# A change to a kernel

A Trainium2 kernel in Tile. Each change is traced through the code before it is run; then its result is given, and at the end why.

## The inputs

From the reference program:

~~~python
kernel_name = 'mk_conv_seq_d4_conv_nhwc256_5b2b37'
~~~

The reference program's inputs, by name, type and shape:

~~~text
x: float32 [4, 64, 256, 256]
L0_conv_z: float32 [1, 256, 33]
L0_conv_Xw1: float32 [33, 64]
L0_conv_Xb1: float32 [64]
L0_conv_Xw2: float32 [64, 64]
L0_conv_Xb2: float32 [64]
L0_conv_Xw3: float32 [64, 64]
L0_conv_Xb3: float32 [64]
L0_conv_Xwo: float32 [64, 64]
L0_conv_Xfreq: float32 [1, 64]
L0_conv_Yw1: float32 [33, 64]
L0_conv_Yb1: float32 [64]
L0_conv_Yw2: float32 [64, 64]
L0_conv_Yb2: float32 [64]
L0_conv_Yw3: float32 [64, 64]
L0_conv_Yb3: float32 [64]
L0_conv_Ywo: float32 [64, 64]
L0_conv_Yfreq: float32 [1, 64]
L0_conv_bias: float32 [64]
L1_conv_v: float32 [2, 1, 1, 256, 256]
L1_conv_conv_w: float32 [2, 64, 64]
L1_conv_tau: float32 [2, 1, 1, 256, 256]
L2_conv_z: float32 [1, 256, 33]
L2_conv_Xw1: float32 [33, 64]
L2_conv_Xb1: float32 [64]
L2_conv_Xw2: float32 [64, 64]
L2_conv_Xb2: float32 [64]
L2_conv_Xw3: float32 [64, 64]
L2_conv_Xb3: float32 [64]
L2_conv_Xwo: float32 [64, 64]
L2_conv_Xfreq: float32 [1, 64]
L2_conv_Yw1: float32 [33, 64]
L2_conv_Yb1: float32 [64]
L2_conv_Yw2: float32 [64, 64]
L2_conv_Yb2: float32 [64]
L2_conv_Yw3: float32 [64, 64]
L2_conv_Yb3: float32 [64]
L2_conv_Ywo: float32 [64, 64]
L2_conv_Yfreq: float32 [1, 64]
L2_conv_bias: float32 [64]
L3_conv_z: float32 [1, 256, 33]
L3_conv_Xw1: float32 [33, 64]
L3_conv_Xb1: float32 [64]
L3_conv_Xw2: float32 [64, 64]
L3_conv_Xb2: float32 [64]
L3_conv_Xw3: float32 [64, 64]
L3_conv_Xb3: float32 [64]
L3_conv_Xwo: float32 [64, 64]
L3_conv_Xfreq: float32 [1, 64]
L3_conv_Yw1: float32 [33, 64]
L3_conv_Yb1: float32 [64]
L3_conv_Yw2: float32 [64, 64]
L3_conv_Yb2: float32 [64]
L3_conv_Yw3: float32 [64, 64]
L3_conv_Yb3: float32 [64]
L3_conv_Ywo: float32 [64, 64]
L3_conv_Yfreq: float32 [1, 64]
L3_conv_bias: float32 [64]
~~~

## The kernel

This version passes the check below.

~~~python
import math
from contextlib import ExitStack
import numpy as np
import concourse.bass as bass
import concourse.tile as tile
from concourse import mybir
from concourse._compat import with_exitstack
F32 = mybir.dt.float32
AF = mybir.ActivationFunctionType
ALU = mybir.AluOpType
PSUM = bass.MemoryType.PSUM
DRAM = bass.MemoryType.DRAM
P = 128
B, C, N = 4, 64, 256
HALF = N // 2
EMB, ORDER = 33, 64
CONV = ("L0_conv_", "L2_conv_", "L3_conv_")
NL = len(CONV)
PERIOD = N + P
REPEATS = 23
GROUPS = 2
NB = B // GROUPS
CI = 4 // NB
M = CI * NB
ROUNDS = C // CI
ROWS = 2 // NB
STEPS = C // ROWS
W = 2 * N
INV_2PI = float(np.float32(1.0 / (2.0 * math.pi)))
ROUND = 12582912.0
C1 = 6.28125
C2 = float(np.float32(round((2.0 * math.pi - C1) * 2**21) / 2**21))
C3 = float(np.float32(2.0 * math.pi - C1 - C2))
PI = float(np.nextafter(np.float32(math.pi), np.float32(0.0)))
@with_exitstack
def conv_haar_kernel(
    ctx: ExitStack, tc: tile.TileContext, x, zT, w1, wbd, cols, decay, bias, haarW, haarH, wcol, wrow, mixT, v, tau, out
):
    nc = tc.nc
    ctx.enter_context(tc.manual_schedule())
    const = ctx.enter_context(tc.tile_pool(name="const", bufs=1))
    dram = ctx.enter_context(tc.tile_pool(name="dram", bufs=1, space=DRAM))
    coef = [dram.tile([C, P, NB, 2, N], F32, tag=f"coef{g}", name=f"coef{g}") for g in range(GROUPS)]
    mixed = [dram.tile([C, P, NB, 2, N], F32, tag=f"mixed{g}", name=f"mixed{g}") for g in range(GROUPS)]
    filt = [dram.tile([P, REPEATS, PERIOD], F32, tag=f"filt{l}", name=f"filt{l}") for l in range(NL)]
    taus = dram.tile([P, 2, 2, N], F32, tag="taus", name="taus")
    def pool(name, bufs, **kw):
        return ctx.enter_context(tc.tile_pool(name=name, bufs=bufs, reuse_waits="tile", **kw))
    ac = pool("ac", 2)
    acps = pool("acps", 4, space=PSUM)
    def big(tag, name, bufs):
        return ac.tile([P, 2 * M, N], F32, tag=tag, name=name, bufs=bufs)
    def image(tag, name, bufs=5):
        return ac.tile([P, 2, N], F32, tag=tag, name=name, bufs=bufs)
    def bank(name):
        return acps.tile([P, 2, N], F32, tag="ps", name=name)
    def load_x(t):
        grp, c0 = t // ROUNDS, t % ROUNDS * CI
        xs = big("in", f"x_{t}", 3)
        for n in range(M):
            src = x[grp * NB + n % NB, c0 + n // NB].rearrange("(k p) j -> p k j", p=P)
            nc.sync.dma_start(xs[:, 2 * n : 2 * n + 2], src)
        return xs
    early = ctx.enter_context(ExitStack())
    mp = early.enter_context(tc.tile_pool(name="mlp", bufs=1))
    mps = early.enter_context(tc.tile_pool(name="mlp_ps", bufs=2, space=PSUM))
    def constant(name, src, shape):
        t = mp.tile(shape, F32, tag=name, name=f"{name}_sb")
        nc.sync.dma_start(t, src)
        return t
    z_sb = constant("z", zT, [EMB, NL, N])
    w1_sb = constant("w1", w1, [EMB, NL, P])
    cols_sb = constant("cols", cols, [P, NL, 4])
    wbd_sb = [constant("wbd0", wbd[:, 0], [P, 3, P])]
    decay_sb = constant("decay", decay, [P, N])
    def network(ls):
        n = len(ls)
        st = {}
        def part(name, width=N, bufs=1):
            return mp.tile([P, n, width], F32, tag=f"{name}{n}", name=f"{name}{ls[0]}", bufs=bufs)
        def layer(d):
            ps = mps.tile([P, n, N], F32, tag="ps", name=f"mlp_ps{ls[0]}{d}")
            u, k = part("u"), part("k")
            for e, l in enumerate(ls):
                if d == 0:
                    nc.tensor.matmul(ps[:, e, :], w1_sb[:, l, :], z_sb[:, l, :], start=True, stop=True)
                else:
                    nc.tensor.matmul(ps[:, e, :], wbd_sb[l][:, d - 1, :], st["h"][:, e, :], start=True, stop=True)
            for e, l in enumerate(ls):
                nc.vector.tensor_scalar(
                    u[:, e, :], ps[:, e, :], cols_sb[:, l, d : d + 1], cols_sb[:, l, 3:4], ALU.add, ALU.mult
                )
            nc.vector.tensor_scalar(k, u, INV_2PI, ROUND, ALU.mult, ALU.add)
            nc.vector.tensor_scalar(k, k, ROUND, None, ALU.subtract)
            for c in (C1, C2, C3):
                nc.vector.scalar_tensor_tensor(u, k, -c, u, ALU.mult, ALU.add)
            nc.vector.tensor_scalar(u, u, PI, -PI, ALU.min, ALU.max)
            st["h"] = part("h", bufs=2)
            nc.scalar.activation(st["h"], u, AF.Sin)
        def last():
            ps = mps.tile([P, n, N], F32, tag="ps", name=f"mlp_out{ls[0]}")
            for e, l in enumerate(ls):
                nc.tensor.matmul(ps[:, e, :], wbd_sb[l][:, 2, :], st["h"][:, e, :], start=True, stop=True)
            padded = part("padded", PERIOD)
            nc.vector.memset(padded, 0.0)
            for e, l in enumerate(ls):
                nc.vector.tensor_tensor(padded[:, e, :N], ps[:, e, :], decay_sb, ALU.mult)
                filters[l] = padded[:, e, :]
        return [lambda d=d: layer(d) for d in range(3)] + [last]
    filters = {}
    QUARTER = C // 4
    def spread(l, q):
        for w in range(2):
            s = slice(w * C + q * QUARTER, w * C + (q + 1) * QUARTER)
            nc.sync.dma_start(filt[l][s], filters[l][s].unsqueeze(1).to_broadcast([QUARTER, REPEATS, PERIOD]))
    def scale_tau():
        wrow_sb = constant("wrow", wrow.partition_broadcast(P), [P, N])
        tau_sb = constant("tau", tau.rearrange("p i h k -> p (i h) k"), [P, 4, N])
        nc.vector.tensor_tensor(tau_sb, tau_sb, wrow_sb.unsqueeze(1).to_broadcast([P, 4, N]), ALU.mult)
        nc.sync.dma_start(taus.rearrange("p i h k -> p (i h) k"), tau_sb)
    first_x = [load_x(0)]
    for p in network([0]):
        p()
    spread(0, 0)
    rest = [lambda q=q: spread(0, q) for q in range(1, 4)]
    rest.append(lambda: wbd_sb.extend(constant(f"wbd{l}", wbd[:, l], [P, 3, P]) for l in (1, 2)))
    rest += network([1, 2])
    rest += [lambda l=l, q=q: spread(l, q) for l in (1, 2) for q in range(4)]
    rest.append(scale_tau)
    haarW_sb = const.tile([P, P], F32, tag="haarW", name="haarW_sb")
    nc.sync.dma_start(haarW_sb, haarW)
    haarH_sb = const.tile([P, 2, P], F32, tag="haarH", name="haarH_sb")
    nc.sync.dma_start(haarH_sb, haarH)
    wcol_sb = const.tile([P, 2], F32, tag="wcol", name="wcol_sb")
    nc.sync.dma_start(wcol_sb, wcol)
    bias_sb = const.tile([P, NL * C], F32, tag="bias", name="bias_sb")
    nc.sync.dma_start(bias_sb, bias.partition_broadcast(P))
    mix_sb = const.tile([P, 2, P], F32, tag="mix", name="mix_sb")
    nc.gpsimd.memset(mix_sb, 0.0)
    for i in range(2):
        for g in range(2):
            s = slice(g * C, (g + 1) * C)
            nc.sync.dma_start(mix_sb[s, i, s], mixT[i])
    def load_toeplitz(l, t, bufs):
        tiles = []
        for e in range(CI):
            c = t % ROUNDS * CI + e
            tile_ = image("toep", f"toep{l}_{t}_{e}", bufs)
            for w in range(2):
                start = (w * C + c) * REPEATS * PERIOD
                src = bass.AP(filt[l].tensor, filt[l].offset + start, [[PERIOD - 8, 16], [PERIOD - 1, 8], [1, N]])
                nc.sync.dma_start(tile_[:, w, :], src)
            tiles.append(tile_)
        return tiles
    def toeplitz(ps, data, t, which):
        for m in range(2):
            cut = bass.ts(m, P)
            nc.tensor.matmul(ps[:, m, :], data[:, 0, cut], t[:, which, :], start=True, stop=False)
            nc.tensor.matmul(ps[:, m, HALF:], data[:, 1, cut], t[:, which, :HALF], start=False, stop=True)
    def forward_free(src, dst, name):
        cur, half = src, HALF
        split = lambda t: t.rearrange("p n (h m) -> p n h m", h=2)
        while half >= 1:
            pair = cur.rearrange("p n (t q) -> p n t q", q=2)
            even, odd = pair[:, :, :, 0], pair[:, :, :, 1]
            if half == 1:
                nc.gpsimd.tensor_tensor(dst[:, :, 0:1], even, odd, ALU.add)
                yield
                nc.gpsimd.tensor_tensor(dst[:, :, HALF : HALF + 1], even, odd, ALU.subtract)
            else:
                m = half // 2
                at = dst.rearrange("p n (h q) -> p n h q", h=2)[:, :, :, m : 2 * m]
                nc.gpsimd.tensor_tensor(at, split(even), split(odd), ALU.subtract)
                yield
                cur = ac.tile([P, 2 * M, half], F32, tag=f"h{half}", name=f"{name}{half}", bufs=1)
                nc.gpsimd.tensor_tensor(cur, even, odd, ALU.add)
            yield
            half //= 2
    def inverse_free(src, dst, name):
        halves = src.rearrange("p n (h q) -> p n h q", h=2)
        cur, half = None, 1
        while half < N:
            o = dst
            if half < HALF:
                o = ac.tile([P, 2 * M, 2 * half], F32, tag=f"h{2 * half}", name=f"{name}{2 * half}", bufs=1)
            if half == 1:
                s, d = src[:, :, 0:1], src[:, :, HALF : HALF + 1]
                even, odd = o[:, :, 0:1], o[:, :, 1:2]
            else:
                m = half // 2
                s, d = cur.rearrange("p n (h m) -> p n h m", h=2), halves[:, :, :, m : 2 * m]
                o2 = o.rearrange("p n (h m q) -> p n h m q", h=2, q=2)
                even, odd = o2[:, :, :, :, 0], o2[:, :, :, :, 1]
            nc.gpsimd.tensor_tensor(even, s, d, ALU.add)
            yield
            nc.gpsimd.tensor_tensor(odd, s, d, ALU.subtract)
            yield
            cur = o
            half *= 2
    def run(ops, count):
        for _ in range(count):
            next(ops, None)
    def phase_a():
        total = GROUPS * ROUNDS
        st = [dict() for _ in range(total + 1)]
        pieces = []
        def load(t):
            if t < total:
                st[t]["x"] = first_x[t] if t < len(first_x) else load_x(t)
                st[t]["toep"] = load_toeplitz(0, t, 4 * CI)
        def rows(t, n):
            s = st[t]
            ps = bank(f"a1ps{n}_{t}")
            toeplitz(ps, s["x"][:, 2 * n : 2 * n + 2], s["toep"][n // NB], 0)
            s["y", n] = image("t0", f"ay{n}_{t}")
            nc.scalar.copy(s["y", n], ps)
        def columns(t, n):
            s = st[t]
            c = t % ROUNDS * CI + n // NB
            if n == 0:
                s["x1"] = big("m0", f"x1_{t}", 2)
            ps = bank(f"a2ps{n}_{t}")
            toeplitz(ps, s["y", n], s["toep"][n // NB], 1)
            cut = slice(2 * n, 2 * n + 2)
            nc.vector.scalar_tensor_tensor(
                s["x1"][:, cut], s["x"][:, cut], bias_sb[:, c : c + 1], ps, ALU.mult, ALU.add
            )
            if n == M - 1:
                s["fw"] = big("m1", f"fw_{t}", 2)
                s["ops"] = forward_free(s["x1"], s["fw"], f"f{t}_")
        def product(t, j):
            s = st[t]
            n, m = j // 2 * 2, j % 2
            if j == 0:
                s["f"] = big("out", f"f_{t}", 2)
            ps = bank(f"a3ps{j}_{t}")
            for e in range(2):
                for k in range(2):
                    nc.tensor.matmul(
                        ps[:, e, bass.ts(k, P)],
                        s["fw"][:, 2 * (n + e) + k, bass.ts(m, P)],
                        haarH_sb[:, k, :],
                        start=True,
                        stop=True,
                    )
            f4 = s["f"].rearrange("p (n m) k -> p n m k", m=2)
            nc.scalar.activation(f4[:, n : n + 2, m, :], ps, AF.Copy, scale=wcol_sb[:, m : m + 1])
        def coarsest(t):
            pairs = st[t]["f"].rearrange("p n (h q) -> p n h q", h=2)[:, :, :, 0]
            sd = ac.tile([P, 2 * M, 2], F32, tag="sd", name=f"sd_{t}", bufs=2)
            nc.gpsimd.tensor_tensor(sd[:, :, 0], pairs[:, :, 0], pairs[:, :, 1], ALU.add)
            nc.gpsimd.tensor_tensor(sd[:, :, 1], pairs[:, :, 0], pairs[:, :, 1], ALU.subtract)
            nc.gpsimd.tensor_copy(pairs, sd)
        def store(t):
            grp, c0 = t // ROUNDS, t % ROUNDS * CI
            for e in range(CI):
                src = st[t]["f"][:, 2 * e * NB : 2 * (e + 1) * NB].rearrange("p (b h) k -> p b h k", h=2)
                nc.sync.dma_start(coef[grp][c0 + e], src)
            st[t].clear()
        def piece(t, j):
            now, last = t < total, t > 0
            if j == 0:
                if t == 0:
                    load(0)
                    load(1)
                load(t + 2)
            if j < M:
                if now:
                    rows(t, j)
                if last:
                    run(st[t - 1]["ops"], 2)
            elif j < 2 * M:
                if now:
                    columns(t, j - M)
                if j == M and t > 1:
                    coarsest(t - 2)
                if j == M + 2 and t > 1:
                    store(t - 2)
            else:
                if last:
                    product(t - 1, j - 2 * M)
                if now:
                    run(st[t]["ops"], 2)
        for t in range(total + 1):
            for j in range(3 * M):
                pieces.append(lambda t=t, j=j: piece(t, j))
        pieces.append(lambda: (coarsest(total - 1), store(total - 1)))
        return pieces
    def phase_b(grp):
        units = 2 * STEPS
        st = [dict() for _ in range(STEPS)]
        un = [dict() for _ in range(units)]
        pieces = []
        def load(s):
            if s >= STEPS:
                return
            d = st[s]
            r0 = s * ROWS
            d["f"] = bp.tile([P, ROWS, NB, W], F32, tag="ft", name=f"ft_{grp}_{s}", bufs=4)
            d["v"] = bp.tile([P, ROWS, 2, W], F32, tag="v", name=f"v_{grp}_{s}", bufs=3)
            d["tau"] = bp.tile([P, ROWS, 2, W], F32, tag="tau", name=f"tau_{grp}_{s}", bufs=3)
            for g in range(2):
                part = slice(g * C, (g + 1) * C)
                rows = slice(g * C + r0, g * C + r0 + ROWS)
                flat = lambda ap: ap.rearrange("r i h k -> (r i h k)").partition_broadcast(C)
                nc.sync.dma_start(
                    d["f"][part].rearrange("p r b w -> p (r b w)"),
                    coef[grp][:, rows].rearrange("c r b h k -> c (r b h k)"),
                )
                nc.sync.dma_start(d["v"][part].rearrange("p r i w -> p (r i w)"), flat(v[rows]))
                nc.sync.dma_start(d["tau"][part].rearrange("p r i w -> p (r i w)"), flat(taus[rows]))
        def data(t):
            return t.rearrange("p r b w -> p (r b) w")
        def weights(t, i):
            return t[:, :, i, :] if ROWS == 2 else t[:, 0, i : i + 1, :].to_broadcast([P, 2, W])
        def mix(u):
            f = data(st[u // 2]["f"])
            un[u]["f4"] = bps.tile([P, 2, W], F32, tag="f4", name=f"f4_{grp}_{u}")
            for j in range(2):
                nc.tensor.matmul(un[u]["f4"][:, j, :], mix_sb[:, u % 2, :], f[:, j, :], start=True, stop=True)
        def multiply(u):
            f4 = un[u]["f4"]
            nc.vector.tensor_tensor(f4, f4, weights(st[u // 2]["v"], u % 2), ALU.mult)
        def sign(u):
            un[u]["m"] = bp.tile([P, 2, W], F32, tag="m", name=f"m_{grp}_{u}", bufs=5)
            nc.scalar.activation(un[u]["m"], un[u]["f4"], AF.Sign)
        def magnitude(u):
            nc.scalar.activation(un[u]["f4"], un[u]["f4"], AF.Abs)
        def less(u):
            f4 = un[u]["f4"]
            nc.vector.tensor_tensor(f4, f4, weights(st[u // 2]["tau"], u % 2), ALU.subtract)
        def threshold(u):
            o = un[u]["f4"] if u % 4 == 3 else un[u]["m"]
            nc.vector.scalar_tensor_tensor(o, un[u]["f4"], 0.0, un[u]["m"], ALU.max, ALU.mult)
        def add(s, which):
            m0 = un[2 * s]["m"]
            if which == 0:
                nc.gpsimd.tensor_tensor(m0, m0, data(st[s]["f"]), ALU.add)
            else:
                st[s]["g"] = bp.tile([P, ROWS, NB, W], F32, tag="gt", name=f"gt_{grp}_{s}", bufs=3)
                if s % 2:
                    nc.vector.tensor_tensor(data(st[s]["g"]), m0, un[2 * s + 1]["f4"], ALU.add)
                else:
                    nc.gpsimd.tensor_tensor(data(st[s]["g"]), m0, un[2 * s + 1]["m"], ALU.add)
        def store(s):
            r0 = s * ROWS
            gt = st[s]["g"]
            if r0 == 0:
                top = gt[:C, 0].rearrange("p b (h k) -> p b h k", h=2)
                sd = bp.tile([C, NB, 2, N], F32, tag="sd", name=f"sd_{grp}", bufs=1)
                nc.vector.tensor_tensor(sd[:, :, 0, :], top[:, :, 0, :], top[:, :, 1, :], ALU.add)
                nc.vector.tensor_tensor(sd[:, :, 1, :], top[:, :, 0, :], top[:, :, 1, :], ALU.subtract)
                nc.vector.tensor_copy(top, sd)
            for g in range(2):
                part = slice(g * C, (g + 1) * C)
                rows = slice(g * C + r0, g * C + r0 + ROWS)
                nc.sync.dma_start(
                    mixed[grp][:, rows].rearrange("c r b h k -> c (r b h k)"), gt[part].rearrange("p r b w -> p (r b w)")
                )
            st[s].clear()
        def piece(u, j):
            s, i = divmod(u, 2)
            if j == 0:
                if u < units:
                    mix(u)
                if 0 < u <= units:
                    less(u - 1)
            elif j == 1:
                if u < units:
                    multiply(u)
                    sign(u)
                if 0 < u <= units:
                    threshold(u - 1)
                    add((u - 1) // 2, 1 - i)
                if i == 0 and s >= 2:
                    store(s - 2)
                    load(s + 2)
            elif u < units:
                magnitude(u)
        def start():
            for s in range(4):
                load(s)
        pieces.append(start)
        for u in range(units + 3):
            for j in range(3):
                pieces.append(lambda u=u, j=j: piece(u, j))
        return pieces
    def phase_c():
        total = GROUPS * ROUNDS
        st = [dict() for _ in range(total)]
        pieces = []
        def load(t):
            if t >= total:
                return
            grp, c0 = t // ROUNDS, t % ROUNDS * CI
            s = st[t]
            s["g"] = big("in", f"g_{t}", 3)
            for e in range(CI):
                dst = s["g"][:, 2 * e * NB : 2 * (e + 1) * NB].rearrange("p (b h) k -> p b h k", h=2)
                nc.sync.dma_start(dst, mixed[grp][c0 + e])
        def filters(t):
            if t < total:
                st[t]["toep"] = [load_toeplitz(l, t, 4 * CI) for l in (1, 2)]
        def sums(t):
            if t < total:
                s = st[t]
                s["ci"] = big("m0", f"ci_{t}", 2)
                s["ops"] = inverse_free(s["g"], s["ci"], f"i{t}_")
        def product(t, n):
            s = st[t]
            ps = bank(f"c1ps{n}_{t}")
            for m in range(2):
                for h in range(2):
                    nc.tensor.matmul(
                        ps[:, m, bass.ts(h, P)], s["ci"][:, 2 * n + h, bass.ts(m, P)], haarW_sb, start=True, stop=True
                    )
            s["y", n] = image("t0", f"cz{n}_{t}")
            nc.scalar.copy(s["y", n], ps)
        def rows(t, l, n):
            s = st[t]
            ps = bank(f"c{l}r{n}_{t}")
            toeplitz(ps, s["y", n], s["toep"][l - 1][n // NB], 0)
            s["half", n] = image("t1", f"ch{l}{n}_{t}")
            nc.scalar.copy(s["half", n], ps)
        def columns(t, l, n):
            s = st[t]
            at = l * C + t % ROUNDS * CI + n // NB
            ps = bank(f"c{l}c{n}_{t}")
            toeplitz(ps, s["half", n], s["toep"][l - 1][n // NB], 1)
            if l == 2:
                if n == 0:
                    s["o"] = big("out", f"o_{t}", 2)
                o = s["o"][:, 2 * n : 2 * n + 2]
            else:
                o = image("t2", f"cy{n}_{t}")
            nc.vector.scalar_tensor_tensor(o, s["y", n], bias_sb[:, at : at + 1], ps, ALU.mult, ALU.add)
            s["y", n] = o
        def store(t):
            grp, c0 = t // ROUNDS, t % ROUNDS * CI
            for n in range(M):
                dst = out[grp * NB + n % NB, c0 + n // NB].rearrange("(k p) j -> p k j", p=P)
                nc.sync.dma_start(dst, st[t]["o"][:, 2 * n : 2 * n + 2])
            st[t].clear()
        def piece(t, j):
            stage, n = divmod(j, M)
            if j == 0:
                if t == 0:
                    load(0)
                    load(1)
                    sums(0)
                    run(st[0]["ops"], 16)
                    filters(0)
                filters(t + 1)
                load(t + 2)
                sums(t + 1)
            if stage == 0:
                product(t, n)
            elif stage % 2:
                rows(t, 1 + stage // 2, n)
            else:
                columns(t, stage // 2, n)
            if j == M + 2 and t > 0:
                store(t - 1)
            if t + 1 < total:
                run(st[t + 1]["ops"], 1)
        for t in range(total):
            for j in range(5 * M):
                pieces.append(lambda t=t, j=j: piece(t, j))
        pieces.append(lambda: store(total - 1))
        return pieces
    def beside(main, side, lead, tail):
        done = 0
        for k, p in enumerate(main):
            p()
            want = len(side) * max(0, k + 1 - lead) // max(1, len(main) - lead - tail)
            for q in side[done:want]:
                q()
            done = max(done, want)
    a, c = phase_a(), phase_c()
    cut_a, cut_c = ROUNDS * 3 * M, ROUNDS * 5 * M
    beside(a[:cut_a], rest, 2, 3 * M)
    early.close()
    bp = pool("b", 2)
    bps = pool("bps", 2, space=PSUM)
    beside(a[cut_a:], phase_b(0), 5 * M, M)
    beside(c[:cut_c], phase_b(1), 2 * M, 10 * M)
    beside(c[cut_c:], [], 0, 0)
def _haar(n):
    m = np.eye(n)
    length = n
    while length > 1:
        e, o = m[:length:2].copy(), m[1:length:2].copy()
        m[: length // 2] = (e + o) * math.sqrt(0.5)
        m[length // 2 : length] = (e - o) * math.sqrt(0.5)
        length //= 2
    return m
def _order():
    at = np.zeros((2, HALF), np.int64)
    for h in range(2):
        at[h, 0] = h
        for q in range(1, HALF):
            m = 1 << (q.bit_length() - 1)
            at[h, q] = m + h * m + q
    return at.reshape(-1)
def _decay():
    t = np.linspace(0.0, 1.0, N, dtype=np.float32)[None, :]
    deltas = np.linspace(math.log(0.01) / 1.5, math.log(0.01) / 0.3, C, dtype=np.float32)[:, None]
    d = np.exp(-t * np.abs(deltas)).astype(np.float32)
    return np.concatenate([d, d / np.float32(2 * N)], axis=0)
def _blocks(a, b):
    m = np.zeros((2 * ORDER, 2 * ORDER), np.float32)
    m[:ORDER, :ORDER] = a
    m[ORDER:, ORDER:] = b
    return m
def kernel(**inputs):
    import concourse.bacc as bacc
    from concourse.bass_utils import run_bass_kernel_spmd
    a = {k: np.asarray(v) for k, v in inputs.items()}
    f = np.ascontiguousarray
    order = _order()
    full = _haar(N)
    w = np.abs(full).max(axis=1)
    v, tau = (
        a[f"L1_conv_{n}"].reshape(2, N, N).transpose(0, 2, 1)[:, order][:, :, order] for n in ("v", "tau")
    )
    by_row = lambda t: f(t.reshape(2, 2, P, N).transpose(2, 0, 1, 3))
    haarH = (w[:, None] * full)[order].reshape(2, P, 2, P)
    haarH = np.stack([haarH[k, :, k].T for k in range(2)], axis=1).astype(np.float32)
    haarH[:, :, 0] = np.abs(haarH[:, :, 0])
    haarW = _haar(P)
    haarW[0] *= math.sqrt(0.5)
    arrays = {
        "x": f(a["x"]),
        "zT": f(np.stack([a[p + "z"].reshape(N, EMB).T for p in CONV], axis=1)),
        "w1": f(np.stack([np.concatenate([a[p + "Xw1"], a[p + "Yw1"]], axis=1) for p in CONV], axis=1)),
        "wbd": f(
            np.stack(
                [np.stack([_blocks(a[p + "X" + w], a[p + "Y" + w]) for w in ("w2", "w3", "wo")], axis=1) for p in CONV],
                axis=1,
            )
        ),
        "cols": f(
            np.stack(
                [
                    np.stack(
                        [np.concatenate([a[p + s + n].reshape(-1) for s in "XY"]) for n in ("b1", "b2", "b3", "freq")],
                        axis=1,
                    )
                    for p in CONV
                ],
                axis=1,
            )
        ),
        "decay": _decay(),
        "bias": f(np.concatenate([a[p + "bias"] for p in CONV])),
        "haarW": haarW.astype(np.float32),
        "haarH": f(haarH),
        "wcol": f(w[order].reshape(2, P).T.astype(np.float32)),
        "wrow": f(w[order].astype(np.float32)),
        "mixT": f(a["L1_conv_conv_w"].transpose(0, 2, 1)),
        "v": by_row(v),
        "tau": by_row(tau),
    }
    nc = bacc.Bacc("TRN2", target_bir_lowering=False, num_devices=1)
    args = [
        nc.dram_tensor(f"in_{n}", m.shape, mybir.dt.from_np(m.dtype), kind="ExternalInput").ap()
        for n, m in arrays.items()
    ]
    args.append(nc.dram_tensor("out", (B, C, N, N), F32, kind="ExternalOutput").ap())
    with tile.TileContext(nc) as tc:
        conv_haar_kernel(tc, *args)
    r = run_bass_kernel_spmd(nc, [{f"in_{n}": m for n, m in arrays.items()}], core_ids=[0])
    return r.results[0]["out"]
~~~

## The check

Each version is built for the chip and then run in the instruction-level simulator with its race detector on. The run must end, and the outputs must be finite and agree with the reference within bounds. A version can fail by a data race, a semaphore race, a deadlock, NaN or inf, wrong values, a read of memory that it has not written, or a refusal by the build. The simulator fills memory that was never written with NaN and refuses most reads of bytes that still belong to an earlier tile. Tile gives a tile its slot at its first write; tiles of one tag take their slots in the order in which the code first writes them, while other ready work may be reordered; a deadlock over slots is found when the kernel is built. The race detector takes semaphore waits and drains, with what follows from them, as order. Queue order serves between TensorE's matmuls and transposes, except in the row-tile case below; on another engine it does not order a compute instruction's write after an earlier compute instruction's read, whatever the distance. It also counts as data races, when nothing orders them, two engines on one PSUM bank and 32-partition quadrant, reads included; two matmuls from different row tiles of one tiling mode into one bank and quadrant; and two Pool instructions in which different Q7 cores both read or both write the same 16 partitions, the cores being counted from each operand's start partition. A wait on an engine's compute instruction covers its earlier compute instructions. Most reads of SBUF or PSUM bytes last written under another tensor's name are refused, padding included.

## Change 1, to the kernel above

~~~diff
--- before.py
+++ after.py
@@ -34,7 +34,7 @@
 PI = float(np.nextafter(np.float32(math.pi), np.float32(0.0)))
 @with_exitstack
 def conv_haar_kernel(
-    ctx: ExitStack, tc: tile.TileContext, x, zT, w1, wbd, cols, decay, bias, haarW, haarH, wcol, wrow, mixT, v, tau, out
+    ctx: ExitStack, tc: tile.TileContext, x, zT, w1, wbd, cols, decay, bias, haarW, haarH, wcol, wrow, mixT, first, v, tau, out
 ):
     nc = tc.nc
     ctx.enter_context(tc.manual_schedule())
@@ -136,11 +136,9 @@
     bias_sb = const.tile([P, NL * C], F32, tag="bias", name="bias_sb")
     nc.sync.dma_start(bias_sb, bias.partition_broadcast(P))
     mix_sb = const.tile([P, 2, P], F32, tag="mix", name="mix_sb")
-    nc.gpsimd.memset(mix_sb, 0.0)
-    for i in range(2):
-        for g in range(2):
-            s = slice(g * C, (g + 1) * C)
-            nc.sync.dma_start(mix_sb[s, i, s], mixT[i])
+    nc.sync.dma_start(mix_sb, mixT)
+    first_sb = const.tile([P, 2], F32, tag="first", name="first_sb")
+    nc.sync.dma_start(first_sb, first)
     def load_toeplitz(l, t, bufs):
         tiles = []
         for e in range(CI):
@@ -299,16 +297,14 @@
             d["f"] = bp.tile([P, ROWS, NB, W], F32, tag="ft", name=f"ft_{grp}_{s}", bufs=4)
             d["v"] = bp.tile([P, ROWS, 2, W], F32, tag="v", name=f"v_{grp}_{s}", bufs=3)
             d["tau"] = bp.tile([P, ROWS, 2, W], F32, tag="tau", name=f"tau_{grp}_{s}", bufs=3)
-            for g in range(2):
-                part = slice(g * C, (g + 1) * C)
-                rows = slice(g * C + r0, g * C + r0 + ROWS)
-                flat = lambda ap: ap.rearrange("r i h k -> (r i h k)").partition_broadcast(C)
-                nc.sync.dma_start(
-                    d["f"][part].rearrange("p r b w -> p (r b w)"),
-                    coef[grp][:, rows].rearrange("c r b h k -> c (r b h k)"),
-                )
-                nc.sync.dma_start(d["v"][part].rearrange("p r i w -> p (r i w)"), flat(v[rows]))
-                nc.sync.dma_start(d["tau"][part].rearrange("p r i w -> p (r i w)"), flat(taus[rows]))
+            nc.sync.dma_start(d["f"].rearrange("p r b w -> p (r b w)"), rows_of(coef[grp], r0))
+            for name, src in (("v", v), ("tau", taus)):
+                flat = bass.AP(src.tensor, src.offset + r0 * 2 * W, [[0, C], [C * 2 * W, 2], [1, ROWS * 2 * W]])
+                nc.sync.dma_start(d[name].rearrange("p r i w -> p (r i w)"), flat)
+        def rows_of(ap, r0):
+            return ap.rearrange("c (g r) b h k -> c g r (b h k)", g=2)[:, :, r0 : r0 + ROWS].rearrange(
+                "c g r e -> c g (r e)"
+            )
         def data(t):
             return t.rearrange("p r b w -> p (r b) w")
         def weights(t, i):
@@ -346,17 +342,13 @@
             r0 = s * ROWS
             gt = st[s]["g"]
             if r0 == 0:
-                top = gt[:C, 0].rearrange("p b (h k) -> p b h k", h=2)
-                sd = bp.tile([C, NB, 2, N], F32, tag="sd", name=f"sd_{grp}", bufs=1)
-                nc.vector.tensor_tensor(sd[:, :, 0, :], top[:, :, 0, :], top[:, :, 1, :], ALU.add)
-                nc.vector.tensor_tensor(sd[:, :, 1, :], top[:, :, 0, :], top[:, :, 1, :], ALU.subtract)
-                nc.vector.tensor_copy(top, sd)
-            for g in range(2):
-                part = slice(g * C, (g + 1) * C)
-                rows = slice(g * C + r0, g * C + r0 + ROWS)
-                nc.sync.dma_start(
-                    mixed[grp][:, rows].rearrange("c r b h k -> c (r b h k)"), gt[part].rearrange("p r b w -> p (r b w)")
-                )
+                top, low = (gt[:, 0].rearrange("p b (h k) -> p b h k", h=2)[:, :, h, :] for h in range(2))
+                d = bp.tile([P, NB, N], F32, tag="sd", name=f"sd_{grp}", bufs=1)
+                one, sign_ = first_sb[:, 0:1], first_sb[:, 1:2]
+                nc.vector.tensor_scalar(d, top, one, None, ALU.mult)
+                nc.vector.scalar_tensor_tensor(top, low, one, top, ALU.mult, ALU.add)
+                nc.vector.scalar_tensor_tensor(low, low, sign_, d, ALU.mult, ALU.add)
+            nc.sync.dma_start(rows_of(mixed[grp], r0), gt.rearrange("p r b w -> p (r b w)"))
             st[s].clear()
         def piece(u, j):
             s, i = divmod(u, 2)
@@ -365,13 +357,12 @@
                     mix(u)
                 if 0 < u <= units:
                     less(u - 1)
+                    threshold(u - 1)
+                    add((u - 1) // 2, 1 - i)
             elif j == 1:
                 if u < units:
                     multiply(u)
                     sign(u)
-                if 0 < u <= units:
-                    threshold(u - 1)
-                    add((u - 1) // 2, 1 - i)
                 if i == 0 and s >= 2:
                     store(s - 2)
                     load(s + 2)
@@ -444,12 +435,6 @@
         def piece(t, j):
             stage, n = divmod(j, M)
             if j == 0:
-                if t == 0:
-                    load(0)
-                    load(1)
-                    sums(0)
-                    run(st[0]["ops"], 16)
-                    filters(0)
                 filters(t + 1)
                 load(t + 2)
                 sums(t + 1)
@@ -463,11 +448,17 @@
                 store(t - 1)
             if t + 1 < total:
                 run(st[t + 1]["ops"], 1)
+        def start():
+            load(0)
+            load(1)
+            filters(0)
+            sums(0)
+        first = [start] + [lambda: None] * 3 + [lambda: run(st[0]["ops"], 2)] * 8
         for t in range(total):
             for j in range(5 * M):
                 pieces.append(lambda t=t, j=j: piece(t, j))
         pieces.append(lambda: store(total - 1))
-        return pieces
+        return first, pieces
     def beside(main, side, lead, tail):
         done = 0
         for k, p in enumerate(main):
@@ -476,13 +467,14 @@
             for q in side[done:want]:
                 q()
             done = max(done, want)
-    a, c = phase_a(), phase_c()
+    a, (c_first, c) = phase_a(), phase_c()
     cut_a, cut_c = ROUNDS * 3 * M, ROUNDS * 5 * M
     beside(a[:cut_a], rest, 2, 3 * M)
     early.close()
     bp = pool("b", 2)
     bps = pool("bps", 2, space=PSUM)
-    beside(a[cut_a:], phase_b(0), 5 * M, M)
+    beside(a[cut_a : -9 * M], phase_b(0), 5 * M, 0)
+    beside(a[-9 * M :], c_first, 2 * M, 0)
     beside(c[:cut_c], phase_b(1), 2 * M, 10 * M)
     beside(c[cut_c:], [], 0, 0)
 def _haar(n):
@@ -529,6 +521,10 @@
     haarH[:, :, 0] = np.abs(haarH[:, :, 0])
     haarW = _haar(P)
     haarW[0] *= math.sqrt(0.5)
+    mix = np.zeros((C, 2, 2, C, 2), np.float32)
+    for g in range(2):
+        mix[:, g, :, :, g] = a["L1_conv_conv_w"].transpose(2, 0, 1)
+    odd = np.arange(P) % 2
     arrays = {
         "x": f(a["x"]),
         "zT": f(np.stack([a[p + "z"].reshape(N, EMB).T for p in CONV], axis=1)),
@@ -557,7 +553,8 @@
         "haarH": f(haarH),
         "wcol": f(w[order].reshape(2, P).T.astype(np.float32)),
         "wrow": f(w[order].astype(np.float32)),
-        "mixT": f(a["L1_conv_conv_w"].transpose(0, 2, 1)),
+        "mixT": f(mix.reshape(P, 2, P)),
+        "first": f(np.stack([1.0 - odd, 2.0 * odd - 1.0], axis=1).astype(np.float32)),
         "v": by_row(v),
         "tau": by_row(tau),
     }
~~~

### Trace

1. The hunks in order, with NB=2, CI=2, M=4, ROUNDS=32, ROWS=1, STEPS=64, W=512.
 - Signature: input `first` is added.
 - Constants: `mix_sb` comes by one DMA and the Pool memset goes; `first_sb` [128,2] is new.
 - Phase b `load`: three DMAs per step; partition becomes 2c+g.
 - Phase b `store`: row-0 fix over 128 partitions with `first_sb`; tag `sd` becomes [P,2,256]; one DMA out.
 - Phase b `piece`: `threshold` and `add` move from j=1 to j=0.
 - Phase c: the t=0 prologue becomes the list `first` (12 entries).
 - Driver: `phase_b(0)` runs beside `a[cut_a:-36]`; `c_first` runs beside `a[-36:]`.
 - Host: new `mix`, `first`.

2. Does the new partition order agree everywhere? `rows_of` gives [64,2,1024], c outer and g inner, against a [128,1024] tile, so p=2c+g. The printed Toeplitz load pairs a [16,8,256] source with a [128,256] tile in the same way. For `v` and `taus`, a row is 2·2·256 = 1024 = 2·W elements, so `[[0,C],[C*2*W,2],[1,2*W]]` at `r0*2*W` reads row g·64+r0. The host fills `mix[:, g, :, :, g]` with [cin,i,cout], and the reshape gives input partition 2·cin+g and output 2·cout+g. These agree, and the DMA covers all of `mix_sb`, so the lost memset leaves no hole.

3. Row-0 fix. Even p: `one`=1, `sign_`=-1, giving top+low and -low+d with d the old top. Odd p: `one`=0, `sign_`=1, giving top and low+0. Row 0 sits in even partitions, so the values are right. `d` is written before `top` changes, both scalars are fp32 [P,1], and all tensors are in SBUF from partition 0. Tile orders the three Vector instructions.

4. Space. `ac` holds 72 (big tags) + 30 (t0..t2) + 16 (toep) KiB + 8,128 bytes for the h tags + 128 bytes for `sd`, that is 129,088 bytes. `b` was 16+12+12+20+12+4 = 76 KiB and is now 74 KiB = 75,776. Const, with each tile padded to 32 bytes, is 512+1024+32+768+1024+32 = 3,392. The sum of 208,256 bytes is under about 208 KiB, and is smaller than before. PSUM is unchanged: 4+2 banks early, 4+4 later.

5. Moved `threshold`/`add`. `less(u-1)` at (u,0) follows `magnitude(u-1)` at (u-1,2), and `threshold(u-1)` follows `less(u-1)`. The f4 tag has 2 slots: `mix(u)` needs f4(u-2), last read at (u-1,0). `load(s+2)` at u=2s, j=1 reuses tau(s-1), last read by `less(2s-1)` at (2s,0). All of these come earlier in code.

6. `phase_b(0)` beside `a[384:745]`: 361 main pieces, 1+131·3 = 394 side pieces, denominator 341. The start falls at k=20, after the last group-0 coefficient store, `store(31)`, at t=33, j=6 (k=18). At k=360 want is 394, so all stores of `mixed[0]` precede `c_first`. In `start`, `load(3)` takes v(0)'s slot (3 slots) before its readers appear in code; `multiply(1)` comes by k=25, before anything queued behind on SP is needed. That existing pattern also shows that a slot's release covers readers written later.

7. `c_first`: `a` has 65·12+1 = 781 pieces, so `a[-36:]` begins at index 745, t=62, j=1. Want is 12·(k-7)//28. `start` runs at k=10 (t=62, j=11). g_0 and g_1 take the `in` slots of x_61 and x_62, both past their last `columns`. The four toep tiles take the slots of rounds 60 and 61. These close.

8. Next the eight entries `lambda: run(st[0]["ops"], 2)`. They drive `inverse_free`, which writes `tag=f"h{2 * half}"` with `bufs=1`; `forward_free` writes `tag=f"h{half}"`, also `bufs=1`, in the same pool. Formerly the inverse began after phase a had ended. Can the two now overlap? Want reaches 5 at k=19 (144//28), 6 at k=21, and 7 at k=24 (204//28). Entry index 4 is the first run, so inverse pairs run after k=19, 21, 24.

9. k=11 is t=63, j=0, so k=19 is t=63, j=8, where `run(st[t]["ops"], 2)` begins the forward transform of round 63. Code order, main before side:
 - k=19: forward writes h128; inverse writes h2 (`i0_2`).
 - k=20: forward h64.
 - k=21: forward h32; inverse reads `i0_2`, writes h4 (`i0_4`).
 - k=22: forward h16.
 - k=23 (t=64, j=0): forward writes h8 (`f63_8`).
 - k=24 (t=64, j=1): forward reads `f63_8` and writes `f63_4`; only afterwards does the inverse read `i0_4` and write `i0_8`.

10. The single h4 slot belongs to `i0_4` when `f63_4` is first written. Its release needs both inverse instructions that read it, the ones that write `i0_8`. On the in-order Pool queue those stand behind the write of `f63_4`.

11. Could reordering the ready work save it? Moving the inverse pair earlier needs h8 for `i0_8`. That tag's one slot belongs to `f63_8`, first written earlier and released only after the forward pair at half=4, whose second instruction is the write of `f63_4`. So `f63_4` waits for `i0_4`'s readers, they wait for h8, and h8 waits for the write of `f63_4`. With first writes of one tag kept in code order, the cycle closes in any order.

12. Remaining: `load(2)` and `filters(1)` in phase c's first piece reuse x_63 and toep 62..63, all past their readers. Group 1's b pieces repeat step 5.

13. Weighing: layout, row fix, space and the b pipeline hold. The crossing of tags h4 and h8 between `f63_` and `i0_` is certain, being fixed by piece counts. The forecast is a slot deadlock found while the kernel is built.

Verdict before the run: it deadlocks (chance of passing: 4 in 100).

### Result

The version deadlocked.

~~~text
DeadlockException: Deadlock detected!
Tile f63_4_9635 (needed by I-9636, InstTensorTensor from kernel.py::174) is waiting for a slot of tag 'h4' of pool 'ac' (bufs=1); all of that tag's slots are held by i0_4_9619.
If the tiles on a line above must be live at the same time, raise bufs= for their tag or give some of them another tag.
  line 567, in kernel: with tile.TileContext(nc) as tc:
~~~

## Trying a fix

Step 11 found it: `f63_4` waits for the one `h4` slot, held by `i0_4`, as the message prints. With one slot per h tag, the repair must keep every `i0_` write behind the last forward pair at k=26. Padding in `first` costs no SBUF; a second full set of h tags would not fit.

~~~diff
--- before.py
+++ after.py
@@ -454,5 +454,5 @@
             filters(0)
             sums(0)
-        first = [start] + [lambda: None] * 3 + [lambda: run(st[0]["ops"], 2)] * 8
+        first = [start] + [lambda: None] * 15 + [lambda: run(st[0]["ops"], 2)] * 8
         for t in range(total):
             for j in range(5 * M):
~~~

The list has 24 entries, so want is 24·(k-7)//28. It first reaches 17 at k=27, after the forward transform's last pair at k=26, and 24 at k=35, so all sixteen inverse operations run. `start` moves to k=9, when x_61, x_62 and toep rounds 60 and 61 already have their last readers in code. No space is added. The remaining risk is a race or a wrong value in the new layout that the deadlock hid. Chance of passing: 88 in 100.

The patched version passed the check.

The run confirms that the build orders the program and the values agree; the patched version was not run on a chip. The patch cures the fault but gives up the overlap of round 63's forward transform with the inverse of `g_0`. The "must" holds only where the inverse follows round 63's forward transform: the whole inverse could also stand before k=19, since round 62's last forward pair is at k=14. With one slot per h tag, a partial overlap does not work. With `i0_2` left at k=19 and `i0_4` moved behind `f63_4`, `f63_2` would wait for the readers of `i0_2`, which write `i0_4`, and `i0_4` would wait for the reader of `f63_4`, which writes `f63_2`.

## Why change 1 failed

The order follows from how the check describes Tile's slots: a tag with `bufs=1` serves its tiles in the code order of their first writes; and each waits for the last use of the one before, which for the h tiles here is its last reader. `forward_free` walks the shared h tags down and `inverse_free` walks them up, so interleaved first writes can cross. Before the change, `run(st[0]["ops"], 16)` stood in phase c's first piece, after the whole of phase a.

On a chip. The build stops while the instructions are being ordered, so no program exists and nothing reaches a chip.

The trace in hindsight. The forecast of a deadlock was right. Steps 8 to 11 decided it, and they hold: step 9 gives the code order, and step 11 closes the cycle even under reordering. The message confirms the `h4` wait; it does not print the `h8` link, which the code settles. Step 6 rests partly on a pattern taken from the passing kernel, that a slot's release covers readers written later. The layout, the row-0 fix and the moved threshold were not run in the failing version, since the build stopped; the patched version keeps them and passes.

To carry over. When a change interleaves two generators that share single-buffer tags, one using the sizes downward and the other upward, list the first writes of each tag in code order, piece by piece, and check that each holder's readers do not need a slot the other still holds.
